# A change to a kernel

A Trainium2 kernel in Tile. Each change is traced through the code before it is run; then its result is given, and at the end why.

## The inputs

From the reference program:

~~~python
kernel_name = 'mk_macaron_d1_jaxref_r4_38c966'
~~~

The reference program's inputs, by name, type and shape:

~~~text
L0_attn_x: float32 [4, 512, 512]
L0_attn_w_in: float32 [2560, 512]
L0_attn_w_out: float32 [512, 512]
L0_ffn_switch_w: float32 [8, 262144]
L0_ffn_switch_b: float32 [8]
L0_ffn_w1: float32 [8, 32, 32]
L0_ffn_b1: float32 [8, 32]
L0_ffn_w2: float32 [8, 32, 32]
L0_ffn_b2: float32 [8, 32]
L0_ffn_w3: float32 [512, 512]
L0_ffn_b3: float32 [512]
~~~

## The kernel

This version passes the check below.

~~~python
from contextlib import ExitStack
import concourse.bass as bass
import concourse.tile as tile
from concourse import mybir
from concourse.masks import make_identity
from concourse._compat import with_exitstack
F32 = mybir.dt.float32
F32R = mybir.dt.float32r
I32 = mybir.dt.int32
AF = mybir.ActivationFunctionType
ALU = mybir.AluOpType
AX = mybir.AxisListType
P = 128
B, S, D = 4, 512, 512
H = 16
HD = D // H
DR = 16
E = 8
NST = S // P
NKC = D // P
CHUNK = 64
LN_EPS = 1e-5
RMS_EPS = 1.1920928955078125e-07
PMIN = 1e-6
RSQRT_SEED = float(0x5F3759DF)
NSET = 2
@with_exitstack
def kernel_body(
    ctx: ExitStack,
    tc: tile.TileContext,
    x: bass.AP,
    w_in: bass.AP,
    w_out: bass.AP,
    switch_w: bass.AP,
    switch_b: bass.AP,
    w1e: bass.AP,
    w2e: bass.AP,
    b12e: bass.AP,
    w3: bass.AP,
    b3: bass.AP,
    out: bass.AP,
):
    nc = tc.nc
    const = ctx.enter_context(tc.tile_pool(name="const", bufs=1))
    big = ctx.enter_context(tc.tile_pool(name="big", bufs=4))
    wts = ctx.enter_context(tc.tile_pool(name="wts", bufs=14))
    stg = ctx.enter_context(tc.tile_pool(name="stg", bufs=2))
    sp = ctx.enter_context(tc.tile_pool(name="sp", bufs=29))
    small = ctx.enter_context(tc.tile_pool(name="small", bufs=2))
    ps_mm = ctx.enter_context(tc.tile_pool(name="ps_mm", bufs=5, space=bass.MemoryType.PSUM))
    ps_aux = ctx.enter_context(tc.tile_pool(name="ps_aux", bufs=3, space=bass.MemoryType.PSUM))
    def mm_bank(name):
        return ps_mm.tile([P, 512], F32, tag="mm", name=name)
    def aux_bank(name):
        return ps_aux.tile([P, 512], F32, tag="aux", name=name)
    def slot(name, dtype=F32):
        return sp.tile([P, 512], dtype, tag="s", name=name)
    x_t = {}
    NPC = D // (2 * HD)
    def load_sw(stage, st):
        t = big.tile([P, NPC, E * 2 * HD], F32, tag="big", name=f"sw{stage}_{st}")
        for i in range(0, NPC, 2):
            nc.sync.dma_start(t[:, i : i + 2, :], switch_w[st, :, i : i + 2, :])
        return t.rearrange("p i (e d) -> p i e d", e=E)
    def load_x(st):
        for b in range(B):
            t = const.tile([P, D], F32, tag=f"x{st}_{b}", name=f"x{st}_{b}")
            nc.sync.dma_start(t, x[b, st * P : (st + 1) * P, :])
            x_t[b, st] = t
    sw1 = []
    for xs in ((0,), (1, 2), (3,), ()):
        for st in xs:
            load_x(st)
        sw1.append(load_sw(1, len(sw1)))
    swb = const.tile([P, E], F32, tag="swb", name="swb")
    nc.scalar.dma_start(swb, switch_b.partition_broadcast(P))
    hb3 = const.tile([P, D], F32, tag="hb3", name="hb3")
    nc.scalar.dma_start(hb3, b3.partition_broadcast(P))
    w1_t = const.tile([P, HD, E], F32, tag="w1_t", name="w1_t")
    w2_t = const.tile([P, HD, E], F32, tag="w2_t", name="w2_t")
    b12_t = const.tile([P, 2, E], F32, tag="b12_t", name="b12_t")
    for j in range(4):
        r = slice(j * HD, (j + 1) * HD)
        nc.scalar.dma_start(w1_t[r], w1e)
        nc.scalar.dma_start(w2_t[r], w2e)
        nc.scalar.dma_start(b12_t[r], b12e)
    ident = const.tile([P, P], F32, tag="ident", name="ident")
    make_identity(nc, ident)
    ones = const.tile([P, P], F32, tag="ones", name="ones")
    nc.gpsimd.memset(ones, 1.0)
    rms_eps = const.tile([P, 1], F32, tag="rms_eps", name="rms_eps")
    nc.gpsimd.memset(rms_eps, RMS_EPS)
    two = const.tile([P, 1], F32, tag="two", name="two")
    nc.gpsimd.memset(two, 2.0)
    lower = const.tile([P, E, E], F32, tag="lower", name="lower")
    nc.gpsimd.memset(lower, 1.0)
    nc.gpsimd.affine_select(
        out=lower,
        in_=lower,
        pattern=[[1, E], [-1, E]],
        compare_op=ALU.is_gt,
        fill=0.0,
        base=0,
        channel_multiplier=0,
    )
    diag = const.tile([P, DR], F32, tag="diag", name="diag")
    nc.vector.tensor_reduce(
        diag, ident.rearrange("p (j d i) -> p d j i", d=DR, i=2), AX.XY, ALU.add
    )
    head = const.tile([P, 4], F32, tag="head", name="head")
    nc.vector.tensor_reduce(head, ident.rearrange("p (j d) -> p j d", d=HD), AX.X, ALU.add)
    pair = const.tile([P, 2], F32, tag="pair", name="pair")
    nc.vector.tensor_add(pair, head[:, 0:2], head[:, 2:4])
    batch = {n: const.tile([P, n], F32, tag=f"batch{n}", name=f"batch{n}") for n in (2, 4)}
    rows = ident.rearrange("p (a d i) -> p a i d", a=2, i=2)
    for a in range(2):
        nc.vector.tensor_reduce(batch[4][:, 2 * a : 2 * a + 2], rows[:, a], AX.X, ALU.add)
    nc.vector.tensor_add(batch[2], batch[4][:, 0:2], batch[4][:, 2:4])
    hm = const.tile([P, 4, 8], F32, tag="hm", name="hm")
    nc.vector.tensor_scalar(
        hm, head.unsqueeze(2).to_broadcast([P, 4, 8]), 1.0 / HD, None, ALU.mult
    )
    spread = const.tile([P, B, 4, HD], F32R, tag="spread", name="spread")
    for b in range(B):
        nc.vector.tensor_copy(
            spread[:, b],
            ident[:, b * HD : (b + 1) * HD]
            .rearrange("p (j r) -> p j r", r=8)[:, :, 0:1]
            .to_broadcast([P, 4, HD]),
        )
    nc.gpsimd.tensor_scalar(hb3, hb3, 0.5, None, ALU.mult)
    bds = []
    for i in range(NSET):
        hi = const.tile([P, 2, P], F32R, tag=f"bdh{i}", name=f"bdh{i}")
        lo = const.tile([P, 2, P], F32R, tag=f"bdl{i}", name=f"bdl{i}")
        w2d = const.tile([P, 2, HD], F32, tag=f"bd2{i}", name=f"bd2{i}")
        for t in (hi, lo, w2d):
            nc.gpsimd.memset(t.bitcast(F32) if t.dtype == F32R else t, 0.0)
        bds.append((hi, lo, w2d))
    def split(src, hi, lo, lo_engine):
        nc.scalar.copy(hi, src)
        lo_engine.tensor_tensor(lo, src, hi, ALU.subtract)
    def load_split(src, name):
        f = stg.tile([P, 512], F32, tag="stg", name=f"{name}_f")
        nc.sync.dma_start(f, src)
        hi = wts.tile([P, 512], F32R, tag="w", name=f"{name}_h")
        lo = wts.tile([P, 512], F32R, tag="w", name=f"{name}_l")
        split(f, hi, lo, nc.gpsimd)
        return hi, lo
    def mm3(ps, a, b, first, last):
        (ah, al), (bh, bl) = a, b
        nc.tensor.matmul(ps, lhsT=ah, rhs=bh, start=first, stop=False)
        nc.tensor.matmul(ps, lhsT=ah, rhs=bl, start=False, stop=False)
        nc.tensor.matmul(ps, lhsT=al, rhs=bh, start=False, stop=last)
    class Norm:
        def __init__(self, srcs, name):
            self.srcs = srcs
            self.r, self.nb = layer_norm(srcs, name)
        def apply(self, i, out, cols=slice(None)):
            nc.scalar.activation(
                out,
                self.srcs[i][:, cols],
                AF.Identity,
                bias=self.nb[:, i : i + 1],
                scale=self.r[:, i : i + 1],
            )
    def layer_norm(srcs, name):
        mv = small.tile([P, 4, 2], F32, tag="mv", name=f"mv_{name}")
        for i, src in enumerate(srcs):
            stats = small.tile([P, nc.vector.BN_STATS_DIM], F32, tag="stats", name=f"st_{name}_{i}")
            nc.vector.bn_stats(stats, src)
            nc.vector.bn_aggr(mv[:, i, :], stats)
        v = small.tile([P, 4], F32, tag="ln_v", name=f"v_{name}")
        nc.vector.tensor_scalar(v, mv[:, :, 1], LN_EPS, None, ALU.add)
        r = small.tile([P, 4], F32, tag="ln_r", name=f"r_{name}")
        nc.vector.tensor_scalar(
            r.bitcast(I32), v.bitcast(I32), -0.5, RSQRT_SEED, ALU.mult, ALU.add
        )
        t = small.tile([P, 4], F32, tag="ln_t", name=f"t_{name}")
        for _ in range(3):
            nc.vector.tensor_mul(t, r, r)
            nc.vector.scalar_tensor_tensor(t, t, -0.5, v, ALU.mult, ALU.mult)
            nc.vector.scalar_tensor_tensor(r, t, 1.5, r, ALU.add, ALU.mult)
        nb = small.tile([P, 4], F32, tag="ln_n", name=f"n_{name}")
        nc.vector.scalar_tensor_tensor(nb, mv[:, :, 0], -1.0, r, ALU.mult, ALU.mult)
        return r, nb
    class Features:
        def __init__(self, xls, name, keep):
            self.xls, self.name, self.keep = xls, name, keep
            self.X = big.tile([P, 2, NKC, S], F32R, tag="big", name=f"X_{name}")
            self.kept = []
        def chunk(self, kc):
            tp = aux_bank(f"tp_{self.name}_{kc}")
            for st in range(NST):
                nc.tensor.transpose(
                    tp[:, st * P : (st + 1) * P], self.xls(st, kc), ident
                )
            split(tp, self.X[:, 0, kc, :], self.X[:, 1, kc, :], nc.vector)
            if self.keep:
                xf = slot(f"xf_{self.name}_{kc}")
                nc.scalar.copy(xf, tp)
                self.kept.append(xf)
        def part(self, kc):
            return self.X[:, 0, kc, :], self.X[:, 1, kc, :]
    class Router:
        def __init__(self, stage, bs):
            self.stage, self.bs = stage, bs
            self.acc = mm_bank(f"acc{stage}")
        def tokens(self, st, sw):
            pairs = self.bs[::2]
            ng = 4 // len(pairs)
            n = D // DR // ng
            for gg in range(n):
                for q in range(4):
                    g = gg * ng + q % ng
                    half, gh = divmod(g, D // DR // 2)
                    sub = D // DR // NPC
                    nc.tensor.matmul(
                        self.acc[q * HD : (q + 1) * HD, : E * DR],
                        lhsT=xp[pairs[q // ng], st, half][:, gh * HD : (gh + 1) * HD],
                        rhs=sw[:, g // sub, :, g % sub * DR : (g % sub + 1) * DR],
                        start=(st == 0 and gg == 0),
                        stop=(st == NST - 1 and gg == n - 1),
                    )
        def finish(self):
            return select(self.stage, self.bs, self.acc)
    def select(stage, bs, acc):
        nb = len(bs)
        block = batch[nb]
        picked = slot(f"picked{stage}")[:, : E * DR].rearrange("p (e d) -> p e d", d=DR)
        nc.vector.tensor_mul(
            picked,
            acc[:, : E * DR].rearrange("p (e d) -> p e d", d=DR),
            diag.unsqueeze(1).to_broadcast([P, E, DR]),
        )
        part = small.tile([P, E], F32, tag="part", name=f"part{stage}")
        nc.vector.tensor_reduce(part, picked, AX.X, ALU.add)
        partb = small.tile([P, nb, E], F32, tag="partb", name=f"partb{stage}")
        nc.vector.tensor_mul(
            partb,
            part.unsqueeze(1).to_broadcast([P, nb, E]),
            block.unsqueeze(2).to_broadcast([P, nb, E]),
        )
        lg = aux_bank(f"lg{stage}")
        nc.tensor.matmul(
            lg[:, : nb * E],
            lhsT=ones,
            rhs=partb.rearrange("p b e -> p (b e)"),
            start=True,
            stop=True,
        )
        probs = small.tile([P, nb, E], F32, tag="probs", name=f"probs{stage}")
        nc.vector.tensor_add(
            probs,
            lg[:, : nb * E].rearrange("p (b e) -> p b e", e=E),
            swb.unsqueeze(1).to_broadcast([P, nb, E]),
        )
        red = small.tile([P, nb], F32, tag="red", name=f"max{stage}")
        nc.vector.tensor_reduce(red, probs, AX.X, ALU.max)
        nc.vector.tensor_sub(probs, probs, red.unsqueeze(2).to_broadcast([P, nb, E]))
        nc.scalar.activation(probs, probs, AF.Exp)
        rsum = small.tile([P, nb], F32, tag="red", name=f"sum{stage}")
        nc.vector.tensor_reduce(rsum, probs, AX.X, ALU.add)
        nc.vector.reciprocal(rsum, rsum)
        nc.vector.tensor_mul(probs, probs, rsum.unsqueeze(2).to_broadcast([P, nb, E]))
        before = small.tile([P, nb, E, E], F32, tag="before", bufs=1, name=f"before{stage}")
        tied = small.tile([P, nb, E, E], F32, tag="tied", bufs=1, name=f"tied{stage}")
        rank = small.tile([P, nb, E], F32, tag="rank", name=f"rank{stage}")
        other = probs.unsqueeze(2).to_broadcast([P, nb, E, E])
        own = probs.unsqueeze(3).to_broadcast([P, nb, E, E])
        nc.vector.tensor_tensor(tied, other, own, ALU.is_equal)
        nc.vector.tensor_tensor(before, other, own, ALU.is_gt)
        nc.vector.tensor_mul(tied, tied, lower.unsqueeze(1).to_broadcast([P, nb, E, E]))
        nc.vector.tensor_add(before, before, tied)
        nc.vector.tensor_reduce(rank, before, AX.X, ALU.add)
        hot = small.tile([P, 2, nb, E], F32, tag="hot", name=f"hot{stage}")
        for k in range(2):
            nc.vector.tensor_scalar(hot[:, k], rank, float(k), None, ALU.is_equal)
        mix = small.tile([P, nb, 3, E], F32, tag="mix", name=f"mix{stage}")
        nc.vector.tensor_scalar(mix[:, :, 0], hot[:, 1], pair[:, 1:2], None, ALU.mult)
        nc.vector.scalar_tensor_tensor(
            mix[:, :, 0], hot[:, 0], pair[:, 0:1], mix[:, :, 0], ALU.mult, ALU.add
        )
        nc.vector.tensor_mul(mix[:, :, 1], mix[:, :, 0], probs)
        nc.vector.tensor_add(mix[:, :, 2], hot[:, 0], hot[:, 1])
        nc.vector.tensor_mul(mix[:, :, 2], mix[:, :, 2], probs)
        bprod = small.tile([P, nb, 2, E], F32, tag="bprod", name=f"bprod{stage}")
        nc.vector.tensor_mul(
            bprod, mix[:, :, 0::2, :], b12_t.unsqueeze(1).to_broadcast([P, nb, 2, E])
        )
        biases = small.tile([P, nb, 2], F32, tag="biases", name=f"biases{stage}")
        nc.vector.tensor_reduce(biases, bprod, AX.X, ALU.add)
        return {b: (hot[:, :, i], mix[:, i], biases[:, i]) for i, b in enumerate(bs)}
    nset = [0]
    def choose(stage, b, chosen):
        hot, mix, biases = chosen
        hi, lo, w2d = bds[nset[0] % NSET]
        nset[0] += 1
        prod = slot(f"prod{stage}_{b}").rearrange("p (k f e) -> p k f e", k=2, e=E)
        nc.vector.tensor_mul(
            prod,
            w1_t.unsqueeze(1).to_broadcast([P, 2, HD, E]),
            hot.unsqueeze(2).to_broadcast([P, 2, HD, E]),
        )
        sel = small.tile([P, 2 * HD], F32, tag="sel", name=f"sel{stage}_{b}")
        nc.vector.tensor_reduce(sel.rearrange("p (k f) -> p k f", k=2), prod, AX.X, ALU.add)
        prod2 = slot(f"prod2{stage}_{b}")[:, : HD * E].rearrange("p (f e) -> p f e", e=E)
        nc.vector.tensor_mul(
            prod2, w2_t, mix[:, 1].unsqueeze(1).to_broadcast([P, HD, E])
        )
        sel2 = small.tile([P, HD], F32, tag="sel2", name=f"sel2{stage}_{b}")
        nc.vector.tensor_reduce(sel2, prod2, AX.X, ALU.add)
        for j in range(4):
            r = slice(j * HD, (j + 1) * HD)
            cols = slice(j % 2 * 2 * HD, (j % 2 + 1) * 2 * HD)
            split(sel[r], hi[r, j // 2, cols], lo[r, j // 2, cols], nc.vector)
        for j in range(2):
            r = slice(j * 2 * HD, (j + 1) * 2 * HD)
            nc.gpsimd.tensor_copy(w2d[r, j, :], sel2[r])
        return hi, lo, w2d, biases
    def load_w3(stage):
        return [load_split(w3[kc], f"w3{stage}_{kc}") for kc in range(NKC)]
    class Ffn:
        def __init__(self, stage, b, xls, last):
            self.stage, self.b, self.last = stage, b, last
            self.feat = Features(xls, f"f{stage}_{b}", True)
            self.hs = {}
            self.oT = []
        def choose(self, chosen):
            self.hi, self.lo, self.w2d, self.biases = choose(self.stage, self.b, chosen)
        def hidden(self, hc):
            self.hs[hc] = []
            for u in range(2):
                n = f"{self.stage}_{self.b}_{hc}_{u}"
                ph = mm_bank(f"ph{n}")
                mm3(ph, (self.hi[:, u, :], self.lo[:, u, :]), self.feat.part(hc), True, True)
                h = wts.tile([P, 512], F32, tag="w", name=f"h{n}")
                nc.scalar.activation(h, ph, AF.Gelu, bias=self.biases[:, 0:1])
                self.hs[hc].append(h)
        def mixed(self, hc):
            n = f"{self.stage}_{self.b}_{hc}"
            po = mm_bank(f"po{n}")
            for u, h in enumerate(self.hs.pop(hc)):
                nc.tensor.matmul(
                    po[u * 2 * HD : (u + 1) * 2 * HD, :],
                    lhsT=self.w2d.rearrange("p h d -> p (h d)"),
                    rhs=h,
                    start=True,
                    stop=True,
                )
            o = self.feat.kept[hc]
            nc.vector.scalar_tensor_tensor(o, po, self.biases[:, 1:2], o, ALU.add, ALU.add)
            oh = slot(f"oh{n}", F32R)
            ol = slot(f"ol{n}", F32R)
            split(o, oh, ol, nc.vector)
            self.oT.append((oh, ol))
        def project(self, w3s, sts=range(NST)):
            b = self.b
            for st in sts:
                t = slice(st * P, (st + 1) * P)
                py = mm_bank(f"py{self.stage}_{b}_{st}")
                for kc in range(NKC):
                    oh, ol = self.oT[kc]
                    mm3(py, (oh[:, t], ol[:, t]), w3s[kc], kc == 0, kc == NKC - 1)
                xs = x_t[b, st]
                nc.vector.scalar_tensor_tensor(xs, py, 0.5, xs, ALU.mult, ALU.add)
                if self.last:
                    nc.sync.dma_start(out[b, t, :], xs)
    def add_b3(b, st):
        nc.gpsimd.tensor_add(x_t[b, st], x_t[b, st], hb3)
    start_t = const.tile([P, S], F32, tag="start", name="start_t")
    nc.gpsimd.memset(start_t, 0.0)
    def load_wi(c, which):
        return load_split(w_in[c, which], f"wi{c}_{which}")
    def proj(name, w, X):
        wh, wl = (t.rearrange("p (k m) -> p k m", k=NKC) for t in w)
        ps = mm_bank(name)
        for kc in range(NKC):
            mm3(
                ps,
                (wh[:, kc, :], wl[:, kc, :]),
                (X[:, 0, kc, :], X[:, 1, kc, :]),
                kc == 0,
                kc == NKC - 1,
            )
        return ps
    class Chunk:
        def __init__(self, c):
            self.c = c
            self.wq = load_wi(c, 0)
            self.qs, self.ys, self.ta, self.v, self.g = {}, {}, {}, {}, {}
        def q(self, b, X):
            c = self.c
            if b == 0:
                self.ms = aux_bank(f"ms{c}")
            pq = proj(f"pq_{c}_{b}", self.wq, X)
            q = slot(f"q_{c}_{b}")
            nc.scalar.copy(q, pq)
            sq = slot(f"sq_{c}_{b}")
            nc.scalar.activation(sq, pq, AF.Square)
            nc.tensor.matmul(
                self.ms[b * HD : (b + 1) * HD, :],
                lhsT=hm.rearrange("p j r -> p (j r)"),
                rhs=sq,
                start=True,
                stop=True,
            )
            self.qs[b] = q
        def norm(self):
            c = self.c
            rq = slot(f"rq_{c}")
            nc.scalar.activation(rq, self.ms, AF.Sqrt, bias=rms_eps)
            nc.vector.reciprocal(rq, rq)
            self.rh = slot(f"rh_{c}", F32R)
            self.rl = slot(f"rl_{c}", F32R)
            split(rq, self.rh, self.rl, nc.vector)
        def load(self):
            self.w = {i: load_wi(self.c, i) for i in (1, 3, 2, 4)}
            self.wo = load_split(w_out[self.c], f"wo{self.c}")
        def memory(self, b, X):
            self.keys(b, X)
            self.values(b, X)
            self.gates(b, X)
        def keys(self, b, X):
            n = f"{self.c}_{b}"
            pk = proj(f"pk_{n}", self.w[1], X)
            t = slot(f"t_{n}")
            nc.scalar.activation(t, pk, AF.Tanh)
            pa = proj(f"pa_{n}", self.w[3], X)
            a = slot(f"a_{n}")
            nc.scalar.activation(a, pa, AF.Sigmoid, bias=two)
            self.ta[b] = (t, a)
        def values(self, b, X):
            n = f"{self.c}_{b}"
            pv = proj(f"pv_{n}", self.w[2], X)
            v = slot(f"v_{n}")
            nc.scalar.copy(v, pv)
            self.v[b] = v
        def gates(self, b, X):
            n = f"{self.c}_{b}"
            v = self.v[b]
            rb = aux_bank(f"rb_{n}")
            lhsT = spread[:, b].rearrange("p j d -> p (j d)")
            nc.tensor.matmul(rb, lhsT=lhsT, rhs=self.rh, start=True, stop=False)
            nc.tensor.matmul(rb, lhsT=lhsT, rhs=self.rl, start=False, stop=True)
            q = self.qs[b]
            nc.vector.tensor_mul(q, rb, q)
            pg = proj(f"pg_{n}", self.w[4], X)
            gate = slot(f"g_{n}")
            nc.scalar.activation(gate, pg, AF.Sigmoid)
            nc.gpsimd.tensor_mul(q, q, gate)
            nc.scalar.activation(gate, pg, AF.Sigmoid, scale=-1.0)
            nc.gpsimd.tensor_mul(gate, gate, v)
            self.g[b] = gate
        def scan(self, b):
            n = f"{self.c}_{b}"
            t, a = self.ta.pop(b)
            v, q, gate = self.v.pop(b), self.qs.pop(b), self.g.pop(b)
            nc.vector.tensor_scalar(a, a, 0.9995, 0.6, ALU.min, ALU.max)
            nc.vector.tensor_copy(
                start_t.rearrange("p (n c) -> p n c", c=CHUNK)[:, :, 0:1],
                a.rearrange("p (n c) -> p n c", c=CHUNK)[:, :, 0:1],
            )
            prefix = slot(f"prefix_{n}")
            nc.vector.tensor_tensor_scan(prefix, a, start_t, 0.0, ALU.mult, ALU.max)
            nc.vector.scalar_tensor_tensor(t, t, 1.0 / PMIN, v, ALU.mult, ALU.mult)
            nc.vector.scalar_tensor_tensor(t, prefix, PMIN, t, ALU.min, ALU.mult)
            nc.vector.tensor_tensor_scan(t, a, t, 0.0, ALU.mult, ALU.add)
            nc.vector.tensor_mul(t, t, q)
            nc.vector.tensor_add(t, t, gate)
            yh = slot(f"yh_{n}", F32R)
            yl = slot(f"yl_{n}", F32R)
            split(t, yh, yl, nc.vector)
            self.ys[b] = (yh, yl)
        def output(self, b):
            yh, yl = self.ys.pop(b)
            for st in range(NST):
                r = slice(st * P, (st + 1) * P)
                pz = aux_bank(f"pz_{self.c}_{b}_{st}")
                mm3(pz, (yh[:, r], yl[:, r]), self.wo, True, True)
                xs = x_t[b, st]
                nc.vector.tensor_add(xs, pz, xs)
    xp = {}
    fs = {}
    def new_xp(stage, bp, st):
        for half in range(2):
            xp[bp, st, half] = slot(f"xp{stage}_{bp}_{st}_{half}")
    def apply_xp(norm, i, b, st):
        for half in range(2):
            cols = slice(half * (D // 2), (half + 1) * (D // 2))
            norm.apply(i, xp[b // 2 * 2, st, half][:, b % 2 :: 2], cols)
        add_b3(b, st)
    def new_ffn(stage, b):
        tiles = {(st, half): xp[b // 2 * 2, st, half] for st in range(NST) for half in range(2)}
        def cols(st, kc):
            return tiles[st, kc // 2][:, kc % 2 * 2 * P + b % 2 : (kc % 2 + 1) * 2 * P : 2]
        fs[stage, b] = Ffn(stage, b, cols, stage == 2)
    def norm_attention(b):
        norm = Norm([x_t[b, st] for st in range(NST)], f"a_{b}")
        xls = []
        for st in range(NST):
            xl = slot(f"xl_{b}_{st}")
            norm.apply(st, xl)
            xls.append(xl)
        return lambda st, kc: xls[st][:, kc * P : (kc + 1) * P]
    def norm_ffn2(b):
        norm = Norm([x_t[b, st] for st in range(NST)], f"r2_{b}")
        for st in range(NST):
            if b % 2 == 0:
                new_xp(2, b, st)
            apply_xp(norm, st, b, st)
    def features(stage, b):
        new_ffn(stage, b)
        for kc in range(NKC):
            fs[stage, b].feat.chunk(kc)
    r1 = Router("1", list(range(B)))
    for st in range(NST):
        norm = Norm([x_t[b, st] for b in range(B)], f"r1_{st}")
        for b in range(B):
            if b % 2 == 0:
                new_xp(1, b, st)
            apply_xp(norm, b, b, st)
    for st in range(NST):
        r1.tokens(st, sw1[st])
        if st and st < 3:
            features(1, st - 1)
    chosen = r1.finish()
    fs[1, 0].choose(chosen[0])
    features(1, 2)
    w3s = load_w3(1)
    c0 = Chunk(0)
    As = {}
    def ffn_units(stage, before, after):
        n = B * NKC
        for u in range(n + 2):
            b, hc = divmod(u, NKC)
            before(u)
            if u < n:
                fs[stage, b].hidden(hc)
            if u == 0:
                new_ffn(stage, 3)
            if u < NKC:
                fs[stage, 3].feat.chunk(hc)
            if 1 <= u <= n:
                fs[stage, (u - 1) // NKC].mixed((u - 1) % NKC)
            if hc == 1 and b + 1 < B:
                fs[stage, b + 1].choose(chosen[b + 1])
            if hc == 1 and b >= 1:
                fs[stage, b - 1].project(w3s)
            after(u)
    def before(u):
        b, hc = divmod(u - 8, NKC)
        if b >= 0:
            if hc == 0:
                As[b] = Features(axl[b], f"a_{b}", False)
            As[b].chunk(hc)
    axl = {}
    def after(u):
        b, hc = divmod(u - 5, NKC)
        if b >= 0 and hc == 0:
            axl[b] = norm_attention(b)
    ffn_units(1, before, after)
    c0.q(0, As[0].X)
    As[2].chunk(2)
    As[2].chunk(3)
    c0.q(1, As[1].X)
    c0.q(2, As[2].X)
    As[3] = Features(axl[3], "a_3", False)
    for kc in range(NKC):
        As[3].chunk(kc)
    c0.q(3, As[3].X)
    ch = c0
    for c in range(NKC - 1):
        ch.norm()
        ch.load()
        for b in range(B):
            ch.memory(b, As[b].X)
            if b:
                ch.output(b - 1)
            ch.scan(b)
        nxt = Chunk(c + 1)
        for b in range(B):
            nxt.q(b, As[b].X)
            if b == 1:
                ch.output(3)
        ch = nxt
    ch.norm()
    ch.load()
    r20 = Router("20", [0, 1])
    ch.memory(0, As[0].X)
    ch.scan(0)
    sw = [load_sw("20", 0)]
    ch.memory(1, As[1].X)
    sw.append(load_sw("20", 1))
    ch.output(0)
    norm_ffn2(0)
    ch.scan(1)
    ch.memory(2, As[2].X)
    sw.append(load_sw("20", 2))
    ch.output(1)
    norm_ffn2(1)
    ch.scan(2)
    w3s = load_w3(2)
    ch.keys(3, As[3].X)
    ch.values(3, As[3].X)
    for st in range(NST):
        if st == 3:
            sw.append(load_sw("20", 3))
        r20.tokens(st, sw[st])
    chosen = r20.finish()
    ch.gates(3, As[3].X)
    features(2, 0)
    fs[2, 0].choose(chosen[0])
    ch.output(2)
    sw = [load_sw("22", st) for st in range(2)]
    ch.scan(3)
    norm_ffn2(2)
    r22 = Router("22", [2, 3])
    def unit(u):
        if u < B * NKC:
            fs[2, u // NKC].hidden(u % NKC)
        if u:
            fs[2, (u - 1) // NKC].mixed((u - 1) % NKC)
    unit(0)
    features(2, 1)
    unit(1)
    ch.output(3)
    norm_ffn2(3)
    unit(2)
    fs[2, 1].choose(chosen[1])
    unit(3)
    for st in range(2):
        r22.tokens(st, sw[st])
        sw.append(load_sw("22", st + 2))
    unit(4)
    unit(5)
    fs[2, 0].project(w3s, range(0, 1))
    r22.tokens(2, sw[2])
    fs[2, 0].project(w3s, range(1, 3))
    r22.tokens(3, sw[3])
    chosen = r22.finish()
    fs[2, 0].project(w3s, range(3, 4))
    unit(6)
    features(2, 2)
    unit(7)
    fs[2, 2].choose(chosen[2])
    unit(8)
    unit(9)
    fs[2, 1].project(w3s)
    features(2, 3)
    unit(10)
    fs[2, 3].choose(chosen[3])
    for u in range(11, B * NKC + 1):
        unit(u)
        if u == 13:
            fs[2, 2].project(w3s)
    fs[2, 3].project(w3s)
def kernel(
    L0_attn_x,
    L0_attn_w_in,
    L0_attn_w_out,
    L0_ffn_switch_w,
    L0_ffn_switch_b,
    L0_ffn_w1,
    L0_ffn_b1,
    L0_ffn_w2,
    L0_ffn_b2,
    L0_ffn_w3,
    L0_ffn_b3,
):
    import numpy as np
    import concourse.bacc as bacc
    from concourse.bass_utils import run_bass_kernel_spmd
    w_in = (
        np.asarray(L0_attn_w_in)
        .reshape(5, NKC, P, NKC, P)
        .transpose(1, 0, 4, 3, 2)
        .reshape(NKC, 5, P, D)
    )
    w_out = np.asarray(L0_attn_w_out).T.reshape(NKC, P, D)
    switch_w = (
        np.asarray(L0_ffn_switch_w)
        .reshape(E, NST, P, D // (2 * HD), 2 * HD)
        .transpose(1, 2, 3, 0, 4)
        .reshape(NST, P, D // (2 * HD), E * 2 * HD)
    )
    w1 = np.asarray(L0_ffn_w1).transpose(2, 1, 0)
    w2 = np.asarray(L0_ffn_w2).transpose(2, 1, 0)
    b12 = np.stack([np.asarray(L0_ffn_b1).T, np.asarray(L0_ffn_b2).T], axis=1)
    w3 = np.asarray(L0_ffn_w3).T.reshape(NKC, P, D)
    nc = bacc.Bacc("TRN2", target_bir_lowering=False, num_devices=1)
    arrays, args = {}, []
    for name, a in (
        ("x", L0_attn_x),
        ("w_in", w_in),
        ("w_out", w_out),
        ("switch_w", switch_w),
        ("switch_b", L0_ffn_switch_b),
        ("w1", w1),
        ("w2", w2),
        ("b12", b12),
        ("w3", w3),
        ("b3", L0_ffn_b3),
    ):
        a = np.ascontiguousarray(a)
        arrays[f"in_{name}"] = a
        args.append(
            nc.dram_tensor(f"in_{name}", a.shape, mybir.dt.from_np(a.dtype), kind="ExternalInput").ap()
        )
    args.append(nc.dram_tensor("out_0", (B, S, D), F32, kind="ExternalOutput").ap())
    with tile.TileContext(nc) as tc:
        kernel_body(tc, *args)
    r = run_bass_kernel_spmd(nc, [arrays], core_ids=[0])
    return r.results[0]["out_0"]
~~~

## The check

Each version is built for the chip and then run in the instruction-level simulator with its race detector on. The run must end, and the outputs must be finite and agree with the reference within bounds. A version can fail by a data race, a semaphore race, a deadlock, NaN or inf, wrong values, a read of memory that it has not written, or a refusal by the build. The simulator fills memory that was never written with NaN and refuses most reads of bytes that still belong to an earlier tile. Tile gives a tile its slot at its first write; tiles of one tag take their slots in the order in which the code first writes them, while other ready work may be reordered; a deadlock over slots is found when the kernel is built. The race detector takes semaphore waits and drains, with what follows from them, as order. Queue order serves between TensorE's matmuls and transposes, except in the row-tile case below; on another engine it does not order a compute instruction's write after an earlier compute instruction's read, whatever the distance. It also counts as data races, when nothing orders them, two engines on one PSUM bank and 32-partition quadrant, reads included; two matmuls from different row tiles of one tiling mode into one bank and quadrant; and two Pool instructions in which different Q7 cores both read or both write the same 16 partitions, the cores being counted from each operand's start partition. A wait on an engine's compute instruction covers its earlier compute instructions. Most reads of SBUF or PSUM bytes last written under another tensor's name are refused, padding included.

## Change 1, to the kernel above

~~~diff
--- before.py
+++ after.py
@@ -708,7 +708,7 @@
             nc.dram_tensor(f"in_{name}", a.shape, mybir.dt.from_np(a.dtype), kind="ExternalInput").ap()
         )
     args.append(nc.dram_tensor("out_0", (B, S, D), F32, kind="ExternalOutput").ap())
-    with tile.TileContext(nc) as tc:
+    with tile.TileContext(nc, linearize=True) as tc:
         kernel_body(tc, *args)
     r = run_bass_kernel_spmd(nc, [arrays], core_ids=[0])
     return r.results[0]["out_0"]
~~~

### Trace

1. The diff has one hunk. `tile.TileContext(nc)` becomes `tile.TileContext(nc, linearize=True)`. No tile, shape, index, engine, tag or `bufs` count changes. What can change is the order in which traced instructions issue, and so the moment at which slots become free.

2. Meaning of the flag. The Trainium skill does not say what `linearize` does, and its implementation is not printed. Its name says the traced instructions become one line, each after the one before in code order. The steps below test that reading. The other reading, one line drawn after a free schedule, would only add waits.

3. Does added order endanger data? Under either reading, extra edges only strengthen existing waits, so races, PSUM bank conflicts and values gain no new hazard. What remains is slots. In strict code order a first write needs a slot whose old tile has had its last reader earlier in the code. The pools `big`, `sp`, `ps_mm`, `ps_aux` and `wts` are counted that way.

4. Tag `big`, 4 slots. The four `sw1` tiles fill it. `features(1, 0)` comes after `r1.tokens(0)` and `tokens(1)`, so `sw1[0]` is free; `features(1, 1)` takes `sw1[1]`, then stages 2 and 3 follow. `As[0]` at u=8 takes the X of `fs[1,0]`, last read by `hidden` at u=3. Late on, `load_sw("20", 3)` sits at st==3, after `tokens(0)` has finished with `sw[0]`, while `As[3]` still lives. The count stays at 4 in code order.

5. Tag `s`, 29 slots, early peak. Sixteen `xp` tiles plus 12 kept features reach 28 during `features(1, 2)`; the eight `xp` tiles of batches 0 and 1 are already dead by then, so the true figure is 20. At u=2 the count is 8 `xp`, 15 kept, then two `oh`/`ol` beside earlier ones, about 26. At u=3 the last eight `xp` tiles go. This fits.

6. PSUM. `acc1` lives while features use only tag `aux`; `acc22` lives beside two `ph`, one `po` and one `py`, within 5. `ms` holds one of 3 `aux` banks until `norm()`, and `tp` and `pz` rotate in the other two. No block here.

7. Tag `w`, 14 slots, stage 1. `w3s = load_w3(1)` takes 4×2 = 8 and `Chunk(0)` takes 2, making 10. In `ffn_units`, `hidden(u)` writes two `h` while the two of u-1 wait for `mixed`, so 10+4 = 14. This is exactly full and legal in code order. At u=17 `fs[1, 3].project(w3s)` releases the eight.

8. Tag `w`, middle chunks. `ch.load()` takes (1,3,2,4)×2 + `wo` 2 = 10, after `wq` had its last reader in `q(3)`. `Chunk(c + 1)` adds 2 beside `wo`, which `output(3)` frees at b==1. This fits.

9. Tag `w`, the last chunk. `ch.load()` again gives 10. `memory(0..2)` read them. Then the code says `w3s = load_w3(2)`, and only afterwards `ch.keys(3, As[3].X)`, `ch.values(3, ...)`, `ch.gates(3, ...)`, which read `self.w[1]`, `[3]`, `[2]`, `[4]`. `wo` is still needed by `output(2)` and `output(3)`. So 10 tiles are live at `load_w3(2)` with 4 slots free. kc=0 takes two and kc=1 takes two, total 14. For kc=2, `nc.scalar.copy(hi, src)` into `w32_2_h` needs a fifteenth.

10. Who frees one? The earliest are `proj(f"pk_...", self.w[1], X)` and `proj(f"pa_...", self.w[3], X)` in `keys(3)`, which come later in the code. Without the flag, those matmuls are ready work needing no new `w` slot, so they can be scheduled past the stalled load; that closes the hazard in the passing version. In strict code order `keys(3)` stands behind the copy, and the copy stands behind `keys(3)`. That is a cycle.

11. Could `h` tiles or `wq` supply a slot? All stage-1 `h` were popped by `mixed` and the last `wq` died at `q(3)`; neither is in the 10. The total demand of 18 against 14 stands.

12. Weighing. Under code-order linearization the cycle is certain on every run and is met while the build schedules, before any data could go wrong. Only the reading in which the line is drawn after scheduling escapes it; the printed lines cannot exclude that. The forecast is a deadlock over `wts` slots at `load_w3(2)`, kc=2.

Verdict before the run: it deadlocks (chance of passing: 17 in 100).

### Result

The version deadlocked.

~~~text
DeadlockException: Deadlock detected!
Tile w32_2_h_3789 (needed by I-3791, InstTensorCopy from kernel.py::141) is waiting for a slot of tag 'w' of pool 'wts' (bufs=14); all of that tag's slots are held by w32_0_h_3777, w32_0_l_3778, w32_1_h_3783, w32_1_l_3784, wi3_1_h_3361, wi3_1_l_3362, wi3_2_h_3373, wi3_2_l_3374, wi3_3_h_3367, wi3_3_l_3368, wi3_4_h_3379, wi3_4_l_3380, wo3_h_3385, wo3_l_3386.
If the tiles on a line above must be live at the same time, raise bufs= for their tag or give some of them another tag.
  line 711, in kernel: with tile.TileContext(nc, linearize=True) as tc:
~~~

## Trying a fix

Step 9 found it: I-3791 needs w32_2_h as a fifteenth 'w' tile beside four w3 halves, eight wi3 tiles and wo3's pair. Its readers stand later, as step 10 says. Loading after `values(3)` leaves only wi3_4 and wo3, four tiles, beside the eight new ones.

~~~diff
--- before.py
+++ after.py
@@ -601,7 +601,7 @@
     norm_ffn2(1)
     ch.scan(2)
-    w3s = load_w3(2)
     ch.keys(3, As[3].X)
     ch.values(3, As[3].X)
+    w3s = load_w3(2)
     for st in range(NST):
         if st == 3:
~~~

The load now peaks at 12 of 14 'w' slots. `gates(3)` frees two; `unit(1)` then reaches 8 + 2 for `wo` + 4 `h`, exactly 14, and `mixed(0)` precedes further writes. Later units reach 12. In code order tag 's' peaks near 26 of 29 in `features(2, 1)`, and 'big' at 4 of 4. PSUM stays within its banks. Values are unchanged. The remaining risk is a fault in the linearized order that this deadlock hid. Chance of passing: 90 in 100.

The patched version passed the check.

The pass confirms that the load fits once `keys(3)` and `values(3)` stand before it, and that no second slot fault was hidden; the peaks in the forecast are counted by hand, not shown by the run, and the patched version was not run on a chip. The count for tag 's' in `features(2, 1)` is too high: it peaks at 23, not near 26. At the first kept feature the live tiles are 16 `xp`, the `yh`/`yl` pair of batch 3, the four kept features of batch 0 and the new one. The transposes of `chunk(1)` then read the four half-0 `xp` tiles of batches 0 and 1 for the last time, before the second kept feature is written. The patch cures the fault for the check and keeps `linearize=True`. It gives up issuing the `w3` load ahead of the three projections in those two calls. "Its readers" should mean those of the `wi3` tiles.

## Why change 1 failed

The rule, that a first write waits until a slot of its tag is free, comes from the message. Before the change the same lines stood in the same order, but other ready work may be reordered: the `keys(3)` matmuls need no new `w` slot, so they could run ahead of the stalled copy. With `linearize=True` they evidently may not, so code order itself has to keep the count within 14.

On a chip. The build stops while the instructions are being ordered, so no program exists and nothing reaches a chip.

The trace in hindsight. The forecast was right. Steps 9 and 10 decided it, and step 11's 18 recounts as 10 + 8.

Step 5 is false in "8 `xp`, 15 kept": fifteen are made by u=2, but `mixed(0)` at u=1 had the last read of the first, so 14 are live. Of the eight `xp` tiles, the four of half 0 had their last read in `chunk(1)` of batch 3 at u=1, so 4 are live and only four are left to go at u=3. With four `oh`/`ol` tiles that gives 4 + 14 + 4 = 22, not about 26, and it does not affect the forecast.

Step 2 rested on a guess from the flag's name, and step 12 left the other reading open. The failing run bears out code order, and the patched version, which differs only in where the load stands in that order, agrees with it.

To carry over. When a change forces instructions into code order, recount each tag's live tiles line by line: a load written before the last readers of the tiles whose slots it needs may pass only because those readers could be reordered ahead of it.
